# A change to a kernel

A Trainium2 kernel in raw Bass. Each change is traced through the code before it is run; then its result is given, and at the end why.

## The inputs

From the reference program:

~~~python
kernel_name = 'mk_seq_postln_d1_jaxref_r8_19f16a'
~~~

The reference program's inputs, by name, type and shape:

~~~text
L0_attn_x: float32 [8, 1024, 128]
L0_attn_w_q: float32 [128, 128]
L0_attn_b_q: float32 [128]
L0_attn_w_k: float32 [128, 128]
L0_attn_b_k: float32 [128]
L0_attn_w_v: float32 [128, 128]
L0_attn_b_v: float32 [128]
L0_attn_w_out: float32 [128, 128]
L0_attn_b_out: float32 [128]
L0_ffn_Wr: float32 [128, 16]
L0_ffn_br: float32 [16]
L0_ffn_W1: float32 [16, 128, 128]
L0_ffn_b1: float32 [16, 128]
L0_ffn_g1: float32 [16, 128]
L0_ffn_be1: float32 [16, 128]
L0_ffn_W2: float32 [16, 128, 128]
L0_ffn_b2: float32 [16, 128]
~~~

## The kernel

This version passes the check below. Parts that the changes do not touch are left out, as marked.

~~~python
from contextlib import ExitStack
import concourse.bass as bass
from concourse import mybir
F32 = mybir.dt.float32
F32R = mybir.dt.float32r
BF16 = mybir.dt.bfloat16
I32 = mybir.dt.int32
U32 = mybir.dt.uint32
ALU = mybir.AluOpType
ACT = mybir.ActivationFunctionType
AX = mybir.AxisListType
P = 128
EPS = 1e-5
def wait(engine, sem, value):
    if isinstance(value, int) and value <= 0:
        return
    engine.wait_ge(sem, value)
class Chain:
    def __init__(self, engine, sem):
        self.engine, self.sem, self.base, self.steps = engine, sem, 0, 0
    def then(self, instruction):
        instruction.then_inc(self.sem, 1)
        self.steps += 1
    def sync(self, behind=0):
        wait(self.engine, self.sem, self.base + self.steps - behind)
    def enter(self, per_iteration, i):
        self.outer, self.per = self.base + self.steps, per_iteration
        self.base, self.steps = self.outer + i * per_iteration, 0
    def leave(self, iterations):
        assert self.steps == self.per, self.steps
        self.base, self.steps = self.outer + iterations * self.per, 0
# ... lines 32 to 40 left out
def walk_groups(engine, groups, step, lead, tail, enter=None, leave=None):
# ... lines 42 to 53 left out
def post_ln_moe_layer(nc, x, w_q, b_q, w_k, b_k, w_v, b_v, w_out, b_out,
                      w_r, b_r, w_1, b_1, g_1, be_1, w_2, b_2, out):
    NB, S, D = x.shape
    E = w_r.shape[1]
    H = w_1.shape[2]
    N = NB * S
    TILES = S // P
    CHUNK = 4
    CHUNKS = NB * TILES // CHUNK
    CW = CHUNK * P
    KT = S // P
    assert D == P and H == P and TILES == 2 * CHUNK and NB % 2 == 0
    SCALE = float(D) ** -0.5
    REGION = N + P
    ROW = D + 4
# ... lines 69 to 71 left out
    with ExitStack() as ctx, ExitStack() as late:
        def sb(name, shape, dt=F32, stack=None):
            return (stack or ctx).enter_context(nc.sbuf_tensor(name, shape, dt))
        def sem(name):
            return ctx.enter_context(nc.semaphore(name))
        routed = nc.dram_tensor("routed_rows", [E * REGION, ROW], F32).ap()
        chosen = nc.dram_tensor("expert_rows", [2 * N, D], F32).ap()
        x_v = x.rearrange("n (p j) d -> n p j d", p=P)
        out_v = out.rearrange("n (p c j) d -> n c p j d", p=P, c=2)
        chosen_v = chosen.rearrange("(n p c j k) d -> n c p j k d", n=NB, p=P, c=2, k=2)
        ident = sb("ident", [P, P])
# ... lines 83 to 89 left out
        ones = sb("ones", [P, P])
        x1_all = sb("x1_all", [P, CHUNKS, CHUNK, D])
        g_rows = sb("g_rows", [E, 2, H])
        g_cols = sb("g_cols", [P, 2, E])
        minus_half = sb("minus_half", [P, CHUNK])
        region_start = sb("region_start", [P, E])
        pad_row = sb("pad_row", [P, ROW])
        base = sb("base", [P, 2, E])
# ... lines 98 to 103 stand in the diff
        tab = sb("tab", [P, 8, E])
        tab_i = sb("tab_i", [P, E], I32)
        per_tile = sb("per_tile", [P, 2, E])
        per_tile2 = sb("per_tile2", [P, 2, E])
        tile_cols = sb("tile_cols", [P, 4])
        expert_cols = sb("expert_cols", [P, 2, P])
        expert_of_tile = sb("expert_of_tile", [P, 2 * P])
        with ExitStack() as early:
            def sb1(name, shape, dt=F32):
                return sb(name, shape, dt, early)
            w_rows = [sb1(f"w_rows{i}", [P, D]) for i in range(4)]
            wT = sb1("wT", [P, 2, D])
            woutT = sb1("woutT", [P, D])
            wvo = sb1("wvo", [P, D])
            bq = sb1("bq", [P, 1])
            bk = sb1("bk", [P, 1])
            bv = sb1("bv", [P, 1])
            bv_cols = sb1("bv_cols", [P, P])
            bout_bc = sb1("bout_bc", [P, D])
            bvo_bc = sb1("bvo_bc", [P, D])
# ... lines 124 to 129 left out
            x_tok = [sb1(f"x_tok{i}", [P, TILES, D]) for i in range(2)]
            xT = sb1("xT", [P, S])
            qkT_hi = [[sb1(f"{n}T_hi{i}", [P, S], F32R) for n in "qk"] for i in range(2)]
            qkT_lo = [[sb1(f"{n}T_lo{i}", [P, S], F32R) for n in "qk"] for i in range(2)]
# ... lines 134 to 141 left out
            summed = sb1("summed", [P, CHUNK, D])
            x1 = [sb1(f"x1_{i}", [P, CHUNK, ROW]) for i in range(2)]
# ... lines 144 to 158 left out
        def sb2(name, shape, dt=F32):
            return sb(name, shape, dt, late)
# ... lines 161 to 163 left out
        normed = [sb2(f"normed{i}", [P, CHUNK, H]) for i in range(2)]
        actT = [sb2(f"actT{i}", [P, CW]) for i in range(2)]
        row_out = [sb2(f"row_out{i}", [P, CHUNK, D]) for i in range(2)]
        is_second = sb2("is_second", [P, CHUNK])
        dest_f = sb2("dest_f", [P, CHUNK])
        gate_part = sb2("gate_part", [P, 3, CHUNK])
        dest = [sb2(f"dest{i}", [P, CHUNK], U32) for i in range(4)]
# ... lines 171 to 191 stand in the diff
             "mask_ready exp_ready rank_ready rank_taken place_ready pad_ready pad_in "
             "table_pe table_ready pool_const cols_ready").split()]
        x_in = [sem(f"x_in{i}") for i in range(2)]
        res_in = [sem(f"res_in{i}") for i in range(2)]
        scattered = [sem(f"scattered{i}") for i in range(2)]
        x1_kept = sem("x1_kept")
        rows_in = [sem(f"rows_in{i}") for i in range(4)]
        (in_turned, inT_ready, hidden_ready, ev_ready, er_ready, normed_ready, norm_turned,
         actT_ready, result_ready) = [sem(n) for n in (
             "in_turned inT_ready hidden_ready ev_ready er_ready normed_ready norm_turned "
             "actT_ready result_ready").split()]
# ... lines 203 to 212 stand in the diff
        def expert_registers(engine, name, groups):
            return [engine.alloc_register(f"{name}{i}") for i in range(CHUNK * groups)]
        def load_experts(engine, registers, group):
            n = len(registers)
            engine.load(registers, tile_table[0:1, bass.ds(group * CHUNK, n)])
# ... lines 218 to 234 stand in the diff
            sp.dma_start(b2_row[:], b_2.rearrange("(a e) h -> a e h", a=1)).then_inc(expert_in, 16)
            def batch(n, p, load=True):
                for c in range(2):
                    wait(sp, attn_taken, 2 * n + c - 1)
                    sp.dma_start(x_res[c][:], x_v[n][:, CHUNK * c:CHUNK * (c + 1), :]).then_inc(res_in[c], 16)
                if load:
                    wait(sp, proj_filled, 8 * n + 2)
                    sp.dma_start(x_tok[p][:], x_v[n + 2]).then_inc(x_in[p], 16)
# ... lines 243 to 251 left out
            for e0 in range(0, E, 4):
                sp.load(ends, base_i[0:1, e0:e0 + 4])
                for i, r in enumerate(ends):
                    e = e0 + i
                    start = sp.snap(r, min_val=e * REGION, max_val=e * REGION + N)
                    sp.dma_start(routed[bass.ds(start, P), :], pad_row[:]).then_inc(pad_in, 16)
            sp.wait_ge(table_ready, 1)
            sp.wait_ge(pad_in, 16 * E)
            for c in range(2):
                sp.wait_ge(scattered[c], 16 * 2 * CHUNK * (CHUNKS // 2))
            row_registers = [sp.alloc_register(f"row{i}") for i in range(CHUNK)]
            def rows(g):
# ... lines 264 to 266 left out
                wait(sp, in_turned, g.number - 3)
                wait(sp, ev_ready, g.number - 3)
                for t, r in enumerate(row_registers):
                    row = sp.snap(r, min_val=0, max_val=E * REGION - P)
                    sp.dma_start(row_in[g.quarter][:, t, :],
                                 routed[bass.ds(row, P), :]).then_inc(rows_in[g.quarter], 16)
# ... lines 273 to 275 left out
            def pair_rows(n, c):
                wait(sp, pair_mixed, 2 * n + c - 1)
                sp.dma_start(pair[c][:], chosen_v[n][c]).then_inc(pair_in[c], 16)
            def store(n, c):
                sp.wait_ge(final_ready, 2 * n + c + 1)
                sp.dma_start(out_v[n][c], final[c][:]).then_inc(final_out[c], 16)
# ... lines 282 to 292 left out
            for c in range(2):
                sp.wait_ge(final_out[c], 16 * NB)
        @block.gpsimd
        def _(pool):
            def hold():
                pool.sem_inc(pool_held, 1)
            pool.iota(iota_i[:, 0:P], [[1, P]], base=0, channel_multiplier=0).then_inc(iota_done, 1)
            pool.iota(iota_i[:, P:P + 1], [[1, 1]], base=0, channel_multiplier=1).then_inc(iota_done, 1)
            pool.memset(minus_half[:], -0.5).then_inc(pool_const, 1)
            pool.memset(ones_h[:], 1.0).then_inc(pool_const, 1)
            pool.memset(pad_row[:], 0.0).then_inc(pool_const, 1)
            pool.memset(x1[0][:], 0.0).then_inc(pool_const, 1)
            pool.memset(x1[1][:], 0.0).then_inc(pool_const, 1)
            pool.wait_ge(pool_const, 5)
# ... lines 307 to 312 stand in the diff
                for t in range(CHUNK):
                    for s in range(2):
                        pool.indirect_dma_start(
# ... lines 316 to 326 stand in the diff
                if g.within(GROUPS):
                    pool.wait_ge(ev_ready, g.number + 1)
                    wait(pool, normed_ready, g.number - 1)
                    pool.tensor_tensor(rstd[:, g.parity, :], var[:, g.parity, :], minus_half[:],
                                       ALU.pow).then_inc(er_ready, 1)
                g = g.ahead(-2)
                if g.within(GROUPS):
                    pool.wait_ge(result_taken, g.number + 1)
                    hold()
                    for t in range(CHUNK):
                        pool.indirect_dma_start(
                            chosen, bass.IndirectOffsetOnAxis(ap=dest[g.quarter][:, t:t + 1], axis=0),
                            row_out[g.parity][:, t, :], None, bounds_check=2 * N - 1,
                            oob_is_err=False).then_inc(delivered[g.parity], 16)
            walk_groups(pool, GROUPS, expert_step, 0, 2)
            def mix(k, n, c):
                pool.wait_ge(pair_in[c], 16 * (n + 1))
# ... lines 344 to 368 stand in the diff
            pe.wait_ge(ident_ready, 1)
# ... lines 370 to 401 stand in the diff
                wait(pe, probs_ready, s - 1)
                q = slice(j * P, (j + 1) * P)
                for h in range(2):
                    k = slice(h * CW, (h + 1) * CW)
                    mm = three_passes(scores[j % 2][:, h, :], qkT_hi[p][0][:, q], qkT_lo[p][0][:, q],
                                      qkT_hi[p][1][:, k], qkT_lo[p][1][:, k])
                mm.then_inc(scores_ready, 1)
            def turn(s, j):
                pe.wait_ge(probs_ready, s + 1)
                for h in range(2):
                    wait(pe, pT_ready, 2 * (s - 1) + h + 1)
                    for t in range(4):
                        k = 4 * h + t
                        mm = pe.transpose(turned[:, h, t * P:(t + 1) * P],
                                          probs[j % 2][:, k * P:(k + 1) * P], ident[:])
                    mm.then_inc(turned_ready, 1)
            def weigh(C, c, vp, r):
                if r == 0:
                    pe.wait_ge(pT_ready, 8 * (C + 1))
                    wait(pe, attnT_copied, C)
                for k in (2 * r, 2 * r + 1):
                    mm = pe.matmul(value_sum[:], v[vp][:, k, :], pT[c][:, k, :], start=(k == 0), stop=(k == KT - 1))
                if r == 3:
                    mm.then_inc(values_ready, 1)
            def turn_back(C):
                pe.wait_ge(attnT_copied, C + 1)
                for t in range(CHUNK):
                    mm = pe.transpose(work[:, t * P:(t + 1) * P], attnT[:, t * P:(t + 1) * P], ident[:])
                mm.then_inc(attn_ready, 1)
            def turn_x1(C, c):
                pe.wait_ge(x1_ready, C + 1)
                for t in range(CHUNK):
                    mm = pe.transpose(work[:, t * P:(t + 1) * P], x1[c][:, t, 0:D], ident[:])
                mm.then_inc(x1_turned, 1)
            def router(C):
                pe.wait_ge(x1T_ready, C + 1)
                for t in range(CHUNK):
                    mm = pe.matmul(work[:, t * E:(t + 1) * E], x1T[:, t * P:(t + 1) * P], wr_sb[:],
                                   start=True, stop=True)
                mm.then_inc(logits_ready, 1)
            def rank_picks(C):
# ... lines 443 to 445 left out
                for t in range(CHUNK):
                    after = CHUNK - t
                    mm = pe.matmul(work[:, (t + 1) * E:(CHUNK + 1) * E].rearrange("p (t e) -> p t e", t=after),
                                   ones_h[:], picked_h[:, t:t + 1, :].to_broadcast([P, after, E]),
                                   start=False, stop=(t == CHUNK - 1))
                mm.then_inc(rank_ready, 1)
            def route(C, c, r):
                if r == 0 and live(C - 2):
                    turn_back(C - 2)
                if r == 1 and live(C - 3):
                    rank_picks(C - 3)
                if r == 2 and live(C - 2):
                    turn_x1(C - 2, c)
                if r == 3 and live(C - 2):
                    router(C - 2)
            def work_free(C, r):
                if r == 0:
                    wait(pe, logits_taken, C - 2)
                if r == 1:
                    wait(pe, attn_taken, C - 1)
                if r == 2:
                    wait(pe, rank_taken, C - 2)
                if r == 3:
                    wait(pe, x1T_ready, C - 1)
            def batch(n, m, p, score_next=True, project_next=True):
                for j in range(TILES):
# ... lines 472 to 476 left out
                    elif score_next:
                        pe.wait_ge(proj_taken, 8 * (n + 1) + 6)
                        score(s + 1, 1 - p, 0)
                    if project_next:
                        if isinstance(n, int):
                            pe.wait_ge(proj_taken, 8 * (n + 1) + j)
                        work_free(C, r)
                        project(n + 1, m + p, 1 - p, j)
                    if live(C - 1):
                        if r == 0 and c == 1:
                            pe.wait_ge(proj_taken, 8 * (n + 1))
                        weigh(C - 1, 1 - c, (1 - p) if c == 0 else p, r)
                    if project_next:
                        if live(C - 2):
                            pe.wait_ge(proj_taken, 8 * (n + 1) + j + 1)
                    else:
# ... lines 493 to 503 stand in the diff
                batch(2 * i + 2, i + 1, 0)
                batch(2 * i + 3, i + 1, 1)
            batch(NB - 2, NB // 2 - 1, 0)
            batch(NB - 1, NB // 2 - 1, 1, score_next=False, project_next=False)
            for C in (CHUNKS, CHUNKS + 1):
                for r in range(4):
                    if C == CHUNKS:
# ... lines 511 to 514 left out
            rank_picks(CHUNKS - 1)
            pe.wait_ge(cols_ready, 2)
            for i in range(4):
                mm = pe.matmul(work[0:1, i * P:(i + 1) * P], tile_cols[:, i:i + 1], ident[:], start=True, stop=True)
            mm.then_inc(table_pe, 1)
            pe.wait_ge(cols_ready, 4)
            for i in range(2):
# ... lines 522 to 527 stand in the diff
                wait(pe, inT_ready, g.number - 1)
                for t in range(CHUNK):
                    mm = pe.transpose(scores[g.parity][:, 0, t * P:(t + 1) * P], row_in[g.quarter][:, t, 0:D], ident[:])
                mm.then_inc(in_turned, 1)
            def first_product(g, experts):
                p = g.parity
                pe.wait_ge(inT_ready, g.number + 1)
                wait(pe, ev_ready, g.number - 1)
                for t in range(CHUNK):
                    mm = pe.matmul(scores[p][:, 1, t * H:(t + 1) * H], inT[p][:, t * P:(t + 1) * P],
                                   w1_sb[:, bass.ds(experts[t], 1), :], start=True, stop=True)
                mm.then_inc(hidden_ready, 1)
            def turn_hidden(g):
                p = g.parity
                pe.wait_ge(normed_ready, g.number + 1)
                for t in range(CHUNK):
                    mm = pe.transpose(turned[:, p, t * P:(t + 1) * P], normed[p][:, t, :], ident[:])
                mm.then_inc(norm_turned, 1)
            def second_bias(g, experts):
                wait(pe, result_taken, g.number - 1)
# ... lines 548 to 551 left out
            def second_product(g, experts):
                pe.wait_ge(actT_ready, g.number + 1)
                dst = (value_sum, work)[g.parity]
                for t in range(CHUNK):
                    mm = pe.matmul(dst[:, t * D:(t + 1) * D], actT[g.parity][:, t * P:(t + 1) * P],
                                   w2_sb[:, bass.ds(experts[t], 1), :], start=False, stop=(t == CHUNK - 1))
                mm.then_inc(result_ready, 1)
# ... lines 559 to 577 left out
                if last.within(GROUPS):
                    second_product(last, experts_last)
            walk_groups(pe, GROUPS, expert_step, 2, 1)
# ... lines 581 to 597 stand in the diff
                wait(act, turned_ready, 2 * (s - 1))
                act.activation(probs[j % 2][:], scores[j % 2][:].rearrange("p a b -> p (a b)"), ACT.Exp,
                               bias=minus_max[:, j % 2:j % 2 + 1],
                               accum_out=total[:, zp * TILES + j:zp * TILES + j + 1]).then_inc(probs_ready, 1)
            def take_turned(s, C, c, r):
                if r == 0:
                    wait(act, values_ready, C - 1)
                for h in range(2):
                    act.wait_ge(turned_ready, 2 * s + h + 1)
                    act.copy(pT[c][:, 4 * h:4 * h + 4, r * P:(r + 1) * P],
                             turned[:, h, :].rearrange("p (k q) -> p k q", k=4)).then_inc(pT_ready, 1)
            def copy_values(C):
# ... lines 610 to 625 stand in the diff
                for j in range(TILES):
                    c, r = j // CHUNK, j % CHUNK
                    s, C = TILES * n + j, 2 * n + c
                    take_turned(s, C, c, r)
                    if project_next:
                        project(n + 1, 1 - p, j)
                    if j < TILES - 1:
# ... lines 633 to 639 stand in the diff
            batch(0, 0)
            batch(1, 1)
            with act.Fori(0, BATCH_LOOPS) as i:
                batch(2 * i + 2, 0)
                batch(2 * i + 3, 1)
            batch(NB - 2, 0)
# ... lines 646 to 653 stand in the diff
            def take_rows(g):
                act.wait_ge(in_turned, g.number + 1)
                wait(act, hidden_ready, g.number - 1)
                act.copy(inT[g.parity][:], scores[g.parity][:, 0, :]).then_inc(inT_ready, 1)
            def gelu(g, experts):
                p = g.parity
                act.wait_ge(norm_turned, g.number + 1)
                for t in range(CHUNK):
                    a = act.activation(actT[p][:, t * P:(t + 1) * P], turned[:, p, t * P:(t + 1) * P], ACT.Gelu,
                                       bias=g_cols[:, 1, bass.ds(experts[t], 1)],
                                       scale=g_cols[:, 0, bass.ds(experts[t], 1)])
                a.then_inc(actT_ready, 1)
            def weigh_results(g):
# ... lines 667 to 672 left out
                for t in range(CHUNK):
                    a = act.activation(row_out[p][:, t, :], src[:, t * D:(t + 1) * D], ACT.Copy,
                                       scale=gate[g.quarter][:, t:t + 1])
                a.then_inc(result_taken, 1)
            def expert_step(g):
# ... lines 678 to 680 left out
                if last.within(GROUPS):
                    gelu(last, load_experts(act, registers, last.number))
# ... lines 683 to 700 stand in the diff
            then, sync = chain.then, chain.sync
            def hold():
                dve.sem_inc(dve_held, 1)
            dve.wait_ge(iota_done, 2)
# ... lines 705 to 708 left out
            dve.tensor_scalar(ident[:], column[:], partition[:, 0:1], None, ALU.is_equal).then_inc(ident_ready, 1)
            then(dve.tensor_scalar(before[:], column[:], partition[:, 0:1], None, ALU.is_gt))
            then(dve.memset(ones[:], 1.0))
            then(dve.memset(picked_h[:], 0.0))
            then(dve.tensor_scalar(region_start[:], expert_ids[:], float(REGION), None, ALU.mult))
            sync()
            then(dve.tensor_copy(base[:, 0, :], region_start[:]))
            for c in range(2):
# ... lines 717 to 753 stand in the diff
                dve.wait_ge(scores_ready, s + 1)
                dve.tensor_reduce(minus_max[:, j % 2:j % 2 + 1], scores[j % 2][:], AX.XY, ALU.max,
                                  negate=True).then_inc(max_ready, 1)
            def attention_rows(C, c, zp, k):
# ... lines 758 to 769 left out
                for t in range(CHUNK):
                    then(dve.bn_stats(stats[:, 0, t, :], summed[:, t, :]))
                sync()
                hold()
# ... lines 774 to 779 stand in the diff
                dve.wait_ge(logits_ready, C + 1)
                dve.tensor_tensor(logits[:], work[:, 0:CHUNK * E].rearrange("p (t e) -> p t e", t=CHUNK),
                                  br_bc[:].rearrange("p (a e) -> p a e", a=1).to_broadcast([P, CHUNK, E]),
                                  ALU.add).then_inc(logits_taken, 1)
                dve.wait_ge(logits_taken, C + 1)
                hold()
# ... lines 786 to 804 left out
                dve.tensor_tensor(picked_h[:, 0:CHUNK, :], picked[:, 0], picked[:, 1], ALU.add).then_inc(mask_ready, 1)
            def take_ranks(C, c):
                dve.wait_ge(rank_ready, C + 1)
                then(dve.tensor_tensor(base[:, 1 - c, :], base[:, c, :], work[:, CHUNK * E:(CHUNK + 1) * E], ALU.add))
                dve.tensor_tensor(rank[:], work[:, 0:CHUNK * E].rearrange("p (t e) -> p t e", t=CHUNK),
                                  base[:, c:c + 1, :].to_broadcast([P, CHUNK, E]), ALU.add).then_inc(rank_taken, 1)
            def place_rows(C, c):
# ... lines 812 to 829 left out
                sync(behind=1)
                then(dve.tensor_scalar(gate_sum[:, 2, :], gate_sum[:, 2, :], 1e-9, None, ALU.max))
                then(dve.tensor_scalar(row_ids[:, c, :], row_ids[:, c, :], 2.0 * S, None, ALU.add))
                sync(behind=1)
                then(dve.reciprocal(gate_sum[:, 3, :], gate_sum[:, 2, :]))
                sync()
# ... lines 836 to 848 stand in the diff
                if r == 1 and live(C - 2):
# ... lines 850 to 858 stand in the diff
                for j in range(TILES):
                    c, r = j // CHUNK, j % CHUNK
# ... lines 861 to 863 left out
                        maximum(s + 1, j + 1)
                    elif score_next:
# ... lines 866 to 879 stand in the diff
            batch(NB - 2, 0)
            batch(NB - 1, 1, score_next=False, project_next=False)
# ... lines 882 to 888 stand in the diff
            sync()
            end = base[:, 0, :]
            dve.tensor_copy(base_i[:], end).then_inc(pad_ready, 1)
            count, count_i = tab[:, 0, :], tab_i
            then(dve.tensor_tensor(count, end, region_start[:], ALU.subtract))
            sync()
            then(dve.tensor_scalar(count, count, float(P - 1), None, ALU.add))
# ... lines 896 to 937 left out
            for i in range(2):
                dve.tensor_scalar(expert_cols[:, i, :], ones[:], tile_cols[:, i:i + 1], None,
                                  ALU.mult).then_inc(cols_ready, 1)
            dve.wait_ge(table_pe, 1)
            dve.tensor_copy(tile_table[:], work[0:1, :]).then_inc(table_ready, 1)
# ... lines 943 to 948 stand in the diff
                p, q = g.parity, g.quarter
                dve.wait_ge(hidden_ready, g.number + 1)
                wait(dve, normed_ready, g.number - 1)
                for t in range(CHUNK):
                    then(dve.tensor_tensor(hidden[p][:, t, :], scores[p][:, 1, t * H:(t + 1) * H],
                                           b1_bc[:, bass.ds(experts[t], 1), :].rearrange("p a h -> p (a h)"), ALU.add))
# ... lines 955 to 974 left out
                dve.tensor_scalar(var[:, p, :], mean_var[:, p, :, 1], EPS, None, ALU.add).then_inc(ev_ready, 1)
                sync()
                dve.tensor_tensor(gate[q][:], gate_part[:, 0, :], gate_part[:, 2, :], ALU.add).then_inc(gate_ready, 1)
            def norm_rows(g):
                p = g.parity
                dve.wait_ge(er_ready, g.number + 1)
                wait(dve, norm_turned, g.number - 1)
# ... lines 982 to 990 left out
                if g.within(GROUPS):
                    hidden_rows(g, experts)
# ... lines 993 to 1020 stand in the diff
def kernel(**inputs):
    import numpy as _np
# ... lines 1023 to 1036 left out
~~~

## The check

Each version is built for the chip and then run in the instruction-level simulator with its race detector on. The run must end, and the outputs must be finite and agree with the reference within bounds. A version can fail by a data race, a semaphore race, a deadlock, NaN or inf, wrong values, a read of memory that it has not written, or a refusal by the build. The simulator fills memory that was never written with NaN and refuses most reads of bytes that still belong to an earlier tile.

## Change 1, to the kernel above

~~~diff
--- before.py
+++ after.py
@@ -98,6 +98,8 @@
         base_i = sb("base_i", [P, E], I32)
         tile_table = sb("tile_table", [1, 4 * P], I32)
         var = sb("var", [P, 2, CHUNK])
+        minus_mean = sb("minus_mean", [P, 2, CHUNK])
+        shift = sb("shift", [P, 2, CHUNK])
         rstd = sb("rstd", [P, 2, CHUNK])
         stats = sb("stats", [P, 2, CHUNK, 6])
         mean_var = sb("mean_var", [P, 2, CHUNK, 2])
@@ -171,21 +173,18 @@
         gate = [sb2(f"gate{i}", [P, CHUNK]) for i in range(4)]
         pair = [sb2(f"pair{i}", [P, CHUNK, 2, D]) for i in range(2)]
         mixed = [sb2(f"mixed{i}", [P, CHUNK, D]) for i in range(2)]
-        total_row = [sb2(f"total_row{i}", [P, CHUNK, D]) for i in range(2)]
-        shift = sb2("shift", [P, 2, CHUNK])
-        minus_mean = sb2("minus_mean", [P, 2, CHUNK])
         final = [sb2(f"final{i}", [P, CHUNK, D]) for i in range(2)]
         scores = [ctx.enter_context(nc.psum_tensor(f"scores{i}", [P, 2, 512], F32)) for i in range(2)]
         turned = ctx.enter_context(nc.psum_tensor("turned", [P, 2, 512], F32))
         value_sum = ctx.enter_context(nc.psum_tensor("value_sum", [P, 512], F32))
         work = ctx.enter_context(nc.psum_tensor("work", [P, 512], F32))
-        (weights_in, consts_in, expert_in, iota_done, ident_ready, setup_pe, setup_dve,
+        (weights_in, consts_in, expert_in, gains_in, iota_done, ident_ready, setup_pe, setup_dve,
          proj_filled, proj_split, proj_taken, scores_ready, max_ready, probs_ready, turned_ready,
          pT_ready, values_ready, attnT_copied, attn_ready, attn_taken,
          var_ready, rstd_ready, x1_ready, x1_turned, x1T_ready, logits_ready, logits_taken,
          mask_ready, exp_ready, rank_ready, rank_taken, place_ready, pad_ready, pad_in,
          table_pe, table_ready, pool_const, cols_ready) = [sem(n) for n in (
-             "weights_in consts_in expert_in iota_done ident_ready setup_pe setup_dve "
+             "weights_in consts_in expert_in gains_in iota_done ident_ready setup_pe setup_dve "
              "proj_filled proj_split proj_taken scores_ready max_ready probs_ready turned_ready "
              "pT_ready values_ready attnT_copied attn_ready attn_taken "
              "var_ready rstd_ready x1_ready x1_turned x1T_ready logits_ready logits_taken "
@@ -203,10 +202,16 @@
         result_taken, gate_ready = sem("result_taken"), sem("gate_ready")
         delivered = [sem(f"delivered{i}") for i in range(2)]
         pair_in = [sem(f"pair_in{i}") for i in range(2)]
-        pair_mixed, fv_ready, fr_ready, final_ready = [sem(n) for n in "pair_mixed fv_ready fr_ready final_ready".split()]
+        pair_mixed, fv_ready, fr_ready, shift_ready, final_ready = [
+            sem(n) for n in "pair_mixed fv_ready fr_ready shift_ready final_ready".split()]
         final_out = [sem(f"final_out{i}") for i in range(2)]
         dve_chain, dve_held, pool_held = sem("dve_chain"), sem("dve_held"), sem("pool_held")
         BATCH_LOOPS = (NB - 4) // 2
+        def projection_bank(n, j):
+            if isinstance(n, int) and n == 0:
+                return (turned[:, 0, :], turned[:, 1, :], scores[0][:, 0, :], scores[0][:, 1, :],
+                        scores[1][:, 0, :], scores[1][:, 1, :])[j % 6]
+            return work
         def live(chunk):
             return not isinstance(chunk, int) or chunk >= 0
         block = ctx.enter_context(nc.Block())
@@ -218,17 +223,17 @@
             return [engine.snap(r, min_val=0, max_val=E - 1) for r in registers]
         @block.sync
         def _(sp):
-            sp.dma_start(x_tok[0][:], x_v[0]).then_inc(x_in[0], 16)
             for i, w in enumerate((w_q, w_k, w_v, w_out)):
                 sp.dma_start(w_rows[i][:], w).then_inc(weights_in, 16)
+            sp.dma_start(x_tok[0][:], x_v[0]).then_inc(x_in[0], 16)
             for dst, b in ((bq, b_q), (bk, b_k), (bv, b_v)):
                 sp.dma_start(dst[:], b.rearrange("(d a) -> d a", a=1)).then_inc(consts_in, 16)
             sp.dma_start(bout_bc[:], b_out.rearrange("(a d) -> a d", a=1).to_broadcast([P, D])).then_inc(consts_in, 16)
             sp.dma_start(wr_sb[:], w_r).then_inc(consts_in, 16)
             sp.dma_start(br_bc[:], b_r.rearrange("(a d) -> a d", a=1).to_broadcast([P, E])).then_inc(consts_in, 16)
+            sp.dma_start(g_rows[:, 0, :], g_1).then_inc(gains_in, 16)
+            sp.dma_start(g_rows[:, 1, :], be_1).then_inc(gains_in, 16)
             sp.dma_start(x_tok[1][:], x_v[1]).then_inc(x_in[1], 16)
-            sp.dma_start(g_rows[:, 0, :], g_1).then_inc(expert_in, 16)
-            sp.dma_start(g_rows[:, 1, :], be_1).then_inc(expert_in, 16)
             sp.dma_start(w1_sb[:], w_1.rearrange("e i h -> i e h")).then_inc(expert_in, 16)
             sp.dma_start(w2_sb[:], w_2.rearrange("e i h -> i e h")).then_inc(expert_in, 16)
             sp.dma_start(b1_bc[:], b_1.rearrange("(a e) h -> a e h", a=1).to_broadcast([P, E, H])).then_inc(expert_in, 16)
@@ -307,6 +312,12 @@
             def scale(C):
                 pool.wait_ge(var_ready, C + 1)
                 pool.tensor_tensor(rstd[:, 0, :], var[:, 0, :], minus_half[:], ALU.pow).then_inc(rstd_ready, 1)
+                pool.wait_ge(rstd_ready, 2 * C + 1)
+                pool.tensor_tensor(shift[:, 0, :], minus_mean[:, 0, :], rstd[:, 0, :], ALU.mult).then_inc(rstd_ready, 1)
+            def keep(C, c):
+                pool.wait_ge(x1_ready, C + 1)
+                pool.tensor_copy(x1_all[:, bass.ds(C, 1), :, :].rearrange("p a t d -> p (a t) d"),
+                                 x1[c][:, :, 0:D]).then_inc(x1_kept, 1)
             def scatter(C, c):
                 pool.wait_ge(place_ready, C + 1)
                 hold()
@@ -316,11 +327,14 @@
                             routed, bass.IndirectOffsetOnAxis(ap=place[c][:, s, t:t + 1], axis=0),
                             x1[c][:, t, :], None).then_inc(scattered[c], 16)
             scale(0)
+            keep(0, 0)
             with pool.Fori(0, CHUNKS // 2 - 1) as i:
                 for c in range(2):
                     scale(2 * i + c + 1)
+                    keep(2 * i + c + 1, 1 - c)
                     scatter(2 * i + c, c)
             scale(CHUNKS - 1)
+            keep(CHUNKS - 1, 1)
             scatter(CHUNKS - 2, 0)
             scatter(CHUNKS - 1, 1)
             def expert_step(g):
@@ -344,25 +358,20 @@
                 wait(pool, fv_ready, k - 1)
                 pool.tensor_tensor(mixed[c][:], pair[c][:, :, 0, :], pair[c][:, :, 1, :],
                                    ALU.add).then_inc(pair_mixed, 1)
-            def scale(k, c):
+            def final_scale(k, c):
                 pool.wait_ge(fv_ready, k + 1)
                 wait(pool, final_ready, k - 1)
                 pool.tensor_tensor(rstd[:, c, :], var[:, c, :], minus_half[:], ALU.pow).then_inc(fr_ready, 1)
-                pool.wait_ge(fr_ready, 2 * k + 1)
-                pool.tensor_tensor(shift[:, c, :], minus_mean[:, c, :], rstd[:, c, :],
-                                   ALU.mult).then_inc(fr_ready, 1)
-            def pair_of_chunks(n):
-                mix(2 * n + 1, n, 1)
-                scale(2 * n, 0)
-                mix(2 * n + 2, n + 1, 0)
-                scale(2 * n + 1, 1)
-            mix(0, 0, 0)
-            pair_of_chunks(0)
+            for k in range(4):
+                mix(k, k // 2, k % 2)
+                if k >= 2:
+                    final_scale(k - 2, k % 2)
             with pool.Fori(0, NB - 2) as i:
-                pair_of_chunks(i + 1)
-            mix(2 * NB - 1, NB - 1, 1)
-            scale(2 * NB - 2, 0)
-            scale(2 * NB - 1, 1)
+                for c in range(2):
+                    mix(2 * i + 4 + c, i + 2, c)
+                    final_scale(2 * i + 2 + c, c)
+            for c in range(2):
+                final_scale(2 * NB - 2 + c, c)
         @block.tensor
         def _(pe):
             pe.wait_ge(weights_in, 64)
@@ -370,32 +379,37 @@
             for i, src in enumerate((0, 1, 3)):
                 mm = pe.transpose(work[:, i * P:(i + 1) * P], w_rows[src][:], ident[:])
             mm.then_inc(setup_pe, 1)
-            pe.wait_ge(setup_dve, 1)
-            pe.matmul(value_sum[:, 0:D], w_rows[2][:], woutT[:], start=True, stop=True)
-            pe.matmul(value_sum[:, D:2 * D], bv_cols[:], woutT[:], start=True, stop=True)
-            pe.wait_ge(expert_in, 96)
-            for i in range(2):
-                mm = pe.transpose(value_sum[:, 2 * D + i * E:2 * D + (i + 1) * E], g_rows[:, i, :], ident[0:E, 0:E])
-            mm.then_inc(setup_pe, 1)
-            pe.wait_ge(setup_dve, 4)
+            def values_setup():
+                pe.wait_ge(setup_dve, 2)
+                pe.matmul(value_sum[:, 0:D], w_rows[2][:], woutT[:], start=True, stop=True)
+                pe.matmul(value_sum[:, D:2 * D], bv_cols[:], woutT[:], start=True, stop=True)
+                pe.wait_ge(gains_in, 32)
+                for i in range(2):
+                    mm = pe.transpose(value_sum[:, 2 * D + i * E:2 * D + (i + 1) * E], g_rows[:, i, :],
+                                      ident[0:E, 0:E])
+                mm.then_inc(setup_pe, 1)
+                pe.wait_ge(setup_dve, 5)
             def three_passes(dst, a_hi, a_lo, b_hi, b_lo, start=True, stop=True):
                 pe.matmul(dst, a_hi, b_hi, start=start, stop=False)
                 pe.matmul(dst, a_hi, b_lo, start=False, stop=False)
                 return pe.matmul(dst, a_lo, b_hi, start=False, stop=stop)
             def project(n, m, p, j):
+                bank = projection_bank(n, j)
                 h = j % 2
                 cols = slice(h * CW, (h + 1) * CW)
                 if j < 2:
                     pe.wait_ge(x_in[p], 16 * (m + 1))
                     for t in range(CHUNK):
-                        mm = pe.transpose(work[:, t * P:(t + 1) * P], x_tok[p][:, h * CHUNK + t, :], ident[:])
+                        mm = pe.transpose(bank[:, t * P:(t + 1) * P], x_tok[p][:, h * CHUNK + t, :], ident[:])
                 elif j < 6:
                     k = (j - 2) // 2
                     pe.wait_ge(proj_taken, 8 * n + 2)
-                    mm = pe.matmul(work[:], wT[:, k, :], xT[:, cols], start=True, stop=True)
+                    if isinstance(n, int) and n == 0:
+                        pe.wait_ge(setup_dve, 1)
+                    mm = pe.matmul(bank[:], wT[:, k, :], xT[:, cols], start=True, stop=True)
                 else:
                     for t in range(CHUNK):
-                        mm = pe.matmul(work[:, t * D:(t + 1) * D],
+                        mm = pe.matmul(bank[:, t * D:(t + 1) * D],
                                        xT[:, h * CW + t * P:h * CW + (t + 1) * P], wvo[:], start=True, stop=True)
                 mm.then_inc(proj_filled, 1)
             def score(s, p, j):
@@ -493,11 +507,12 @@
                         work_free(C, r)
                     route(C, c, r)
             for j in range(TILES):
-                if j:
-                    pe.wait_ge(proj_taken, j)
+                if j == 6:
+                    values_setup()
                 project(0, 0, 0, j)
+            pe.wait_ge(proj_taken, 6)
+            score(0, 0, 0)
             pe.wait_ge(proj_taken, 8)
-            score(0, 0, 0)
             batch(0, 0, 0)
             batch(1, 0, 1)
             with pe.Fori(0, BATCH_LOOPS) as i:
@@ -522,6 +537,7 @@
                 mm = pe.matmul(value_sum[:, i * P:(i + 1) * P], expert_cols[:, i, :], ident[:], start=True, stop=True)
             mm.then_inc(table_pe, 1)
             pe.wait_ge(table_ready, 1)
+            pe.wait_ge(expert_in, 64)
             registers = expert_registers(pe, "expert", 3)
             def turn_rows(g):
                 pe.wait_ge(rows_in[g.quarter], 16 * CHUNK * (g.fours + 1))
@@ -581,17 +597,18 @@
         @block.scalar
         def _(act):
             act.preload_act_table(ACT.Exp)
-            act.wait_ge(setup_dve, 4)
             def project(n, p, j):
-                h = j % 2
+                h, bank = j % 2, projection_bank(n, j)
                 cols = slice(h * CW, (h + 1) * CW)
                 if j < 6:
                     act.wait_ge(proj_filled, 8 * n + j + 1)
                 if j < 2:
-                    act.copy(xT[:, cols], work[:]).then_inc(proj_taken, 1)
+                    act.copy(xT[:, cols], bank[:]).then_inc(proj_taken, 1)
                 elif j < 6:
                     k = (j - 2) // 2
-                    act.activation(qkT_hi[p][k][:, cols], work[:], ACT.Identity,
+                    if isinstance(n, int) and n == 0:
+                        act.wait_ge(setup_dve, 2)
+                    act.activation(qkT_hi[p][k][:, cols], bank[:], ACT.Identity,
                                    bias=(bq, bk)[k][:, 0:1]).then_inc(proj_split, 1)
             def exponent(s, j, zp):
                 act.wait_ge(max_ready, s + 1)
@@ -610,16 +627,23 @@
                 act.wait_ge(values_ready, C + 1)
                 wait(act, attn_ready, C)
                 act.copy(attnT[:], value_sum[:]).then_inc(attnT_copied, 1)
-            def route(C, c, r):
+            def normalise(C, c, k):
+                act.wait_ge(rstd_ready, 2 * C + 2)
+                wait(act, scattered[c], 16 * 2 * CHUNK * k)
+                for t in range(CHUNK):
+                    a = act.activation(x1[c][:, t, 0:D], summed[:, t, :], ACT.Identity,
+                                       bias=shift[:, 0, t:t + 1], scale=rstd[:, 0, t:t + 1])
+                a.then_inc(x1_ready, 1)
+            def route(C, c, r, k):
                 if r == 1 and live(C - 3):
                     act.wait_ge(mask_ready, C - 2)
                     act.activation(expd[:], shifted[:], ACT.Exp).then_inc(exp_ready, 1)
+                if r == 1 and live(C - 2) and k is not None:
+                    normalise(C - 2, c, k)
                 if r == 2 and live(C - 2):
                     act.wait_ge(x1_turned, C - 1)
                     wait(act, logits_ready, C - 2)
                     act.copy(x1T[:], work[:]).then_inc(x1T_ready, 1)
-                    act.copy(x1_all[:, bass.ds(C - 2, 1), :, :].rearrange("p a t d -> p (a t) d"),
-                             x1[c][:, :, 0:D]).then_inc(x1_kept, 1)
                 if r == 3 and live(C - 1) and (not isinstance(C, int) or C <= CHUNKS):
                     copy_values(C - 1)
             def batch(n, p, score_next=True, project_next=True):
@@ -633,7 +657,7 @@
                         exponent(s + 1, j + 1, p)
                     elif score_next:
                         exponent(s + 1, 0, 1 - p)
-                    route(C, c, r)
+                    route(C, c, r, n - 1)
             for j in range(TILES):
                 project(0, 0, j)
             exponent(0, 0, 0)
@@ -646,8 +670,8 @@
             batch(NB - 1, 1, score_next=False, project_next=False)
             for C in (CHUNKS, CHUNKS + 1):
                 for r in range(4):
-                    route(C, C % 2, r)
-            route(CHUNKS + 2, 0, 1)
+                    route(C, C % 2, r, NB - 1)
+            route(CHUNKS + 2, 0, 1, None)
             act.preload_act_table(ACT.Gelu)
             act.wait_ge(table_ready, 1)
             registers = expert_registers(act, "expert", 1)
@@ -683,18 +707,18 @@
                 if g.ahead(2).within(GROUPS):
                     take_rows(g.ahead(2))
             walk_groups(act, GROUPS, expert_step, 2, 2)
-            def normalise(k, n, c):
-                act.wait_ge(fr_ready, 2 * k + 2)
+            def final_rows(k, n, c):
+                act.wait_ge(shift_ready, k + 1)
                 wait(act, final_out[c], 16 * n)
                 for t in range(CHUNK):
-                    a = act.activation(final[c][:, t, :], total_row[c][:, t, :], ACT.Identity,
-                                       bias=shift[:, c, t:t + 1], scale=rstd[:, c, t:t + 1])
+                    a = act.activation(final[c][:, t, :], x1_all[:, bass.ds(k, 1), t, :].rearrange("p a d -> p (a d)"),
+                                       ACT.Identity, bias=shift[:, c, t:t + 1], scale=rstd[:, c, t:t + 1])
                 a.then_inc(final_ready, 1)
             for c in range(2):
-                normalise(c, 0, c)
+                final_rows(c, 0, c)
             with act.Fori(0, NB - 1) as i:
                 for c in range(2):
-                    normalise(2 * i + 2 + c, i + 1, c)
+                    final_rows(2 * i + 2 + c, i + 1, c)
         @block.vector
         def _(dve):
             chain = Chain(dve, dve_chain)
@@ -717,37 +741,36 @@
                 for t in range(CHUNK):
                     then(dve.tensor_scalar(row_ids[:, c, t:t + 1], partition[:], 2.0 * TILES,
                                            2.0 * (CHUNK * c + t), ALU.mult, ALU.add))
-            dve.wait_ge(pool_const, 5)
-            then(dve.memset(pad_row[:, D:D + 1], 2.0 * N))
-            then(dve.memset(pad_row[:, D + 1:D + 2], -1.0))
-            dve.wait_ge(consts_in, 96)
-            then(dve.tensor_scalar(bq[:], bq[:], SCALE, None, ALU.mult))
-            then(dve.tensor_scalar(bv_cols[:], ones[:], bv[:, 0:1], None, ALU.mult))
+            sync()
             dve.wait_ge(setup_pe, 1)
             then(dve.tensor_scalar(wT[:, 0, :], work[:, 0:D], SCALE, None, ALU.mult))
             then(dve.tensor_copy(wT[:, 1, :], work[:, D:2 * D]))
             dve.tensor_copy(woutT[:], work[:, 2 * D:3 * D]).then_inc(setup_dve, 1)
-            dve.wait_ge(setup_pe, 2)
-            dve.tensor_copy(wvo[:], value_sum[:, 0:D]).then_inc(setup_dve, 1)
-            dve.tensor_tensor(bvo_bc[:], value_sum[:, D:2 * D], bout_bc[:], ALU.add).then_inc(setup_dve, 1)
-            dve.tensor_copy(g_cols[:], value_sum[:, 2 * D:2 * D + 2 * E].rearrange("p (a e) -> p a e", a=2))\
-                .then_inc(setup_dve, 1)
-            dve.wait_ge(setup_dve, 4)
-            sync()
+            dve.wait_ge(consts_in, 96)
+            then(dve.tensor_scalar(bq[:], bq[:], SCALE, None, ALU.mult))
+            dve.tensor_scalar(bv_cols[:], ones[:], bv[:, 0:1], None, ALU.mult).then_inc(setup_dve, 1)
+            sync()
+            def take_values_setup():
+                dve.wait_ge(setup_pe, 2)
+                dve.tensor_copy(wvo[:], value_sum[:, 0:D]).then_inc(setup_dve, 1)
+                dve.tensor_tensor(bvo_bc[:], value_sum[:, D:2 * D], bout_bc[:], ALU.add).then_inc(setup_dve, 1)
+                dve.tensor_copy(g_cols[:], value_sum[:, 2 * D:2 * D + 2 * E].rearrange("p (a e) -> p a e", a=2))\
+                    .then_inc(setup_dve, 1)
+                dve.wait_ge(setup_dve, 5)
             def project(n, p, j):
-                h = j % 2
+                h, bank = j % 2, projection_bank(n, j)
                 cols = slice(h * CW, (h + 1) * CW)
                 if 2 <= j < 6:
                     k = (j - 2) // 2
                     dve.wait_ge(proj_split, 4 * n + j - 1)
-                    dve.scalar_tensor_tensor(out=qkT_lo[p][k][:, cols], in0=work[:], scalar=(bq, bk)[k][:, 0:1],
+                    dve.scalar_tensor_tensor(out=qkT_lo[p][k][:, cols], in0=bank[:], scalar=(bq, bk)[k][:, 0:1],
                                              in1=qkT_hi[p][k][:, cols].bitcast(F32), op0=ALU.add,
                                              op1=ALU.subtract).then_inc(proj_taken, 1)
                 elif j >= 6:
                     dve.wait_ge(proj_filled, 8 * n + j + 1)
                     wait(dve, values_ready, 2 * (n - 2) + 2)
                     dve.tensor_tensor(v[p][:, h * CHUNK:(h + 1) * CHUNK, :],
-                                      work[:].rearrange("p (t d) -> p t d", t=CHUNK),
+                                      bank[:].rearrange("p (t d) -> p t d", t=CHUNK),
                                       bvo_bc[:].rearrange("p (a d) -> p a d", a=1).to_broadcast([P, CHUNK, D]),
                                       ALU.add).then_inc(proj_taken, 1)
             def maximum(s, j):
@@ -774,6 +797,7 @@
                 for t in range(CHUNK):
                     then(dve.bn_aggr(mean_var[:, 0, t, :], stats[:, 0, t, :]))
                 sync()
+                then(dve.tensor_scalar(minus_mean[:, 0, :], mean_var[:, 0, :, 0], -1.0, None, ALU.mult))
                 dve.tensor_scalar(var[:, 0, :], mean_var[:, 0, :, 1], EPS, None, ALU.add)\
                     .then_inc(var_ready, 1)
             def pick_experts(C, c):
@@ -836,13 +860,6 @@
                 dve.tensor_tensor(x1[c][:, :, D + 2:D + 4], gate_p[:],
                                   gate_sum[:, 3, :].rearrange("p (t a) -> p t a", a=1).to_broadcast([P, CHUNK, 2]),
                                   ALU.mult).then_inc(place_ready, 1)
-            def normalise(C, c, k):
-                dve.wait_ge(rstd_ready, C + 1)
-                wait(dve, scattered[c], 16 * 2 * CHUNK * k)
-                for t in range(CHUNK):
-                    a = dve.tensor_scalar(x1[c][:, t, 0:D], summed[:, t, :], mean_var[:, 0, t, 0:1],
-                                          rstd[:, 0, t:t + 1], ALU.subtract, ALU.mult)
-                a.then_inc(x1_ready, 1)
             def route_before(C, c, r, zp, k):
                 if r == 0 and live(C - 3):
                     pick_experts(C - 3, 1 - c)
@@ -850,9 +867,7 @@
                     attention_rows(C - 2, c, zp, k)
                 if r == 2 and live(C - 3):
                     take_ranks(C - 3, 1 - c)
-            def route_after(C, c, r, k):
-                if r == 1 and live(C - 2):
-                    normalise(C - 2, c, k)
+            def route_after(C, c, r):
                 if r == 2 and live(C - 3):
                     place_rows(C - 3, 1 - c)
             def batch(n, p, score_next=True, project_next=True):
@@ -866,14 +881,19 @@
                         maximum(s + 1, 0)
                     if project_next:
                         project(n + 1, 1 - p, j)
-                    route_after(C, c, r, n - 1)
+                    route_after(C, c, r)
             for j in range(TILES):
+                if j == 6:
+                    take_values_setup()
                 project(0, 0, j)
             maximum(0, 0)
+            dve.wait_ge(pool_const, 5)
+            then(dve.memset(pad_row[:, D:D + 1], 2.0 * N))
+            then(dve.memset(pad_row[:, D + 1:D + 2], -1.0))
             batch(0, 0)
             batch(1, 1)
             with dve.Fori(0, BATCH_LOOPS) as i:
-                chain.enter(4 * 36, i)
+                chain.enter(4 * 37, i)
                 batch(2 * i + 2, 0)
                 batch(2 * i + 3, 1)
             chain.leave(BATCH_LOOPS)
@@ -882,7 +902,7 @@
             for C in (CHUNKS, CHUNKS + 1):
                 for r in range(4):
                     route_before(C, C % 2, r, 1, NB - 1)
-                    route_after(C, C % 2, r, NB - 1)
+                    route_after(C, C % 2, r)
             pick_experts(CHUNKS - 1, 1)
             take_ranks(CHUNKS - 1, 1)
             place_rows(CHUNKS - 1, 1)
@@ -943,6 +963,7 @@
             dve.wait_ge(table_pe, 2)
             then(dve.tensor_copy(expert_of_tile[:], value_sum[:, 0:2 * P]))
             dve.wait_ge(table_ready, 1)
+            dve.wait_ge(expert_in, 64)
             sync()
             registers = expert_registers(dve, "expert", 1)
             def hidden_rows(g, experts):
@@ -993,28 +1014,42 @@
             per_step = 3 * CHUNK + 6
             walk_groups(dve, GROUPS, expert_step, 0, 1,
                         enter=lambda i: chain.enter(4 * per_step, i), leave=chain.leave)
+            def final_rows(k):
+                return x1_all[:, bass.ds(k, 1), :, :].rearrange("p a t d -> p (a t) d")
             def final_statistics(k, c):
                 dve.wait_ge(pair_mixed, k + 1)
+                then(dve.tensor_tensor(final_rows(k), mixed[c][:], final_rows(k), ALU.add))
+                sync()
+                hold()
+                rows = final_rows(k)
+                for t in range(CHUNK):
+                    then(dve.bn_stats(stats[:, c, t, :], rows[:, t, :]))
+                sync()
+                hold()
+                for t in range(CHUNK):
+                    then(dve.bn_aggr(mean_var[:, c, t, :], stats[:, c, t, :]))
+                wait(dve, fr_ready, k - 1)
+                sync()
+                dve.tensor_scalar(var[:, c, :], mean_var[:, c, :, 1], EPS, None, ALU.add).then_inc(fv_ready, 1)
+                wait(dve, shift_ready, k - 1)
+                then(dve.tensor_scalar(minus_mean[:, c, :], mean_var[:, c, :, 0], -1.0, None, ALU.mult))
+            def final_shift(k, c):
+                dve.wait_ge(fr_ready, k + 1)
                 wait(dve, final_ready, k - 1)
-                residual = x1_all[:, bass.ds(k, 1), :, :].rearrange("p a t d -> p (a t) d")
-                then(dve.tensor_tensor(total_row[c][:], mixed[c][:], residual, ALU.add))
-                sync()
-                for t in range(CHUNK):
-                    then(dve.bn_stats(stats[:, c, t, :], total_row[c][:, t, :]))
-                sync()
-                hold()
-                for t in range(CHUNK):
-                    then(dve.bn_aggr(mean_var[:, c, t, :], stats[:, c, t, :]))
-                sync()
-                then(dve.tensor_scalar(minus_mean[:, c, :], mean_var[:, c, :, 0], -1.0, None, ALU.mult))
-                dve.tensor_scalar(var[:, c, :], mean_var[:, c, :, 1], EPS, None, ALU.add).then_inc(fv_ready, 1)
-            for c in range(2):
-                final_statistics(c, c)
-            with dve.Fori(0, NB - 1) as i:
+                sync(behind=0)
+                dve.tensor_tensor(shift[:, c, :], minus_mean[:, c, :], rstd[:, c, :], ALU.mult).then_inc(shift_ready, 1)
+            for k in range(4):
+                if k >= 2:
+                    final_shift(k - 2, k % 2)
+                final_statistics(k, k % 2)
+            with dve.Fori(0, NB - 2) as i:
                 chain.enter(2 * (2 * CHUNK + 2), i)
                 for c in range(2):
-                    final_statistics(2 * i + 2 + c, c)
-            chain.leave(NB - 1)
+                    final_shift(2 * i + 2 + c, c)
+                    final_statistics(2 * i + 4 + c, c)
+            chain.leave(NB - 2)
+            for c in range(2):
+                final_shift(2 * NB - 2 + c, c)
 _INS = ["L0_attn_x", "L0_attn_w_q", "L0_attn_b_q", "L0_attn_w_k", "L0_attn_b_k", "L0_attn_w_v", "L0_attn_b_v",
         "L0_attn_w_out", "L0_attn_b_out", "L0_ffn_Wr", "L0_ffn_br", "L0_ffn_W1", "L0_ffn_b1", "L0_ffn_g1",
         "L0_ffn_be1", "L0_ffn_W2", "L0_ffn_b2"]
~~~

### Trace

1. Hunks in order.
- `minus_mean` and `shift` move to the outer stack, and `total_row` goes.
- New semaphores `gains_in` and `shift_ready`; `projection_bank` spreads batch 0 over six PSUM banks.
- SP: weights come before x, and gains leave `expert_in`.
- Pool: `scale` adds shift, `keep` copies x1 into `x1_all`, and the final phase becomes `final_scale`.
- PE: `values_setup` is delayed, the per-j `proj_taken` waits go, and there is a new `expert_in` wait.
- ACT: `normalise` arrives from DVE, the `x1_all` copy leaves, and `final_rows` reads `x1_all`.
- DVE: setup is reordered, `minus_mean` added, chain count 4*37, and the final phase adds in place with `final_shift`.

2. Setup counts. `setup_dve` goes 1 at woutT, 2 at bv_cols, then 3, 4, 5. PE's first `wT` matmul waits for 1; both wT writes precede woutT on DVE, whose queue the Trainium skill's PSUM page calls strict FIFO. ACT waits for 2, and scaled `bq` precedes that increment. Does `bv_cols` read `ones` early? The `sync()` after row_ids covers the memset. `bk` arrives by `consts_in` 96 before value 2. Those reads are ordered.

3. Banks of batch 0. j=0,1 use turned halves; j=2,3 scores[0]; j=4,5 scores[1]; j=6,7 turned again. The tensors take 2+2+2+1+1 = 8 banks. ACT on j=3 while DVE reads j=2 touches different banks. Can j=6 overwrite turned[0] while ACT reads it? PE passed `proj_taken` 2 at j=2. Can the 2 come from others? DVE's first increment needs `proj_split` 1, which needs the j=2 matmul, itself behind 2. No mixed meeting of that wait exists.

4. `score(0,0,0)` after `proj_taken` 6 writes both scores[0] banks. Value 6 covers DVE's reads through j=5, and ACT's reads precede them. The j=6,7 evacuations are in turned; `pe.wait_ge(proj_taken, 8)` precedes batch(0), hence `turn`. `work` is next written by project(1) after 8, long after DVE took wT/woutT.

5. `values_setup` cycle? PE waits for `setup_dve` 5 at j=6; DVE reaches `take_values_setup` after projects 2 to 5, which need only ACT splits and `setup_dve` 2. PE raises `setup_pe` to 2 before its wait for 5. Gains are 2*16 = 32, matching `gains_in`. The remaining expert loads are w1, w2, b1, b2, so 64, waited on by PE and DVE. ACT's g_cols read follows `table_ready`, raised by DVE after g_cols. No cycle appears.

6. Moved pad memsets. DVE waits for `pool_const` 5 before batch(0). ACT's new write to x1[c] follows Pool's `rstd_ready`, raised after Pool's own wait for 5. Both orders hold.

7. Steady state, C=2. DVE writes minus_mean then var, raising `var_ready` to 3; Pool makes rstd (`rstd_ready` 5), waits 2*2+1=5, makes shift (6); ACT waits for 2*2+2=6. The waited FIFO instruction is later than minus_mean on DVE. ACT waits for scattered[0] of 128*k with k=1: eight DMAs of 16 for chunk 0. Pool issued scatter(0) before scale(2), so no cycle. For the tail C=CHUNKS, k=NB-1 counts earlier uses of x1[0] exactly.

8. Did DVE lose protection for `summed`? ACT now reads it. DVE's next attention_rows needs `attn_ready` from turn_back(C+1); PE issues that after turn_x1(C), which waited for `x1_ready` C+1. The wait at the head of attention_rows is in left-out lines. PE is the producer of its input, so `summed` cannot be formed sooner.

9. DVE also lost the `scattered` wait while place_rows writes x1's tail columns and `place`. pick_experts waits for `logits_ready` C+1; PE's router follows x1T, turn_x1, `x1_ready`, and ACT's scattered wait. The chain closes transitively. rstd/shift reuse at C+1 sits behind `var_ready` C+2, which is after the same `x1_ready`.

10. `keep`: [P,4,128] on both sides, SBUF only, so Pool may do it. Could ACT's write at C+2 overtake keep(C)? It needs `rstd_ready` of scale(C+2), a later Pool instruction; each Q7 core takes instructions in turn and completion needs all eight. Later DVE reads of `x1_all` come behind `pair_mixed`, also later on Pool. `x1_kept` still gets one increment per chunk.

11. Chain counts. Main loop: one added `then` per chunk, four chunks, 4*36+4 = 4*37. Final: 1+4+4+1 = 10 = 2*CHUNK+2 per chunk, doubled for two. The asserts match.

12. Final phase, first trips. DVE: stat 0, 1, shift 0, stat 2, shift 1, stat 3. Pool: mix 0, 1, 2, scale 0, mix 3, scale 1. mix 2 waits for `fv_ready` 1; shift 0 for `fr_ready` 1; stat 2 for `pair_mixed` 3. Middle k=4: stat 4 writes var[0] after `fr_ready` 3, and minus_mean[0] after shift 2 with `shift_ready` 3. scale 4 waits for `final_ready` 3, so rstd[0] was read by ACT. Last loop trip i=NB-3 reaches mix 2NB-1, followed by scales 2NB-2 and 2NB-1. ACT's `x1_all` read waits for `shift_ready` k+1, behind the synced add.

13. Could SP block this? Pool now needs mix(k+2) before scale(k), where formerly mix(k+1) sufficed. `store(n,c)` waits for final k; if SP issued it before pair_rows(n+1,c), a cycle would form. That order stands in left-out lines. pair_rows(n+1,c) waits only for `pair_mixed` 2n+c+1, so prefetching it first is possible. Printed lines do not show a cycle.

14. SBUF: two 32-byte tensors per partition move outward while two 2 KiB `total_row` tensors go, so growth is negligible.

15. Weighing: no printed line yields a fault. The riskiest new access is ACT reading `summed`, closed by PE's `x1_ready` wait before the next `attn_ready`. The remaining doubt is SP's unseen final order. The forecast is a pass.

Verdict before the run: it passes the check (chance of passing: 79 in 100).

### Result

The version passed the check.

## Why change 1 passed

A near version failed with a semaphore race:

~~~text
SemaphoreRace: The program ends on core 0 but no engine of the core is ordered after these semaphore increments. Wait for each on core 0 before the program ends (a plain Pool drain also waits for Pool's own DMAs):
  semaphore $102 expert_in: SP (I-69) (incremented it to 64)
~~~

From that version to this one:

~~~diff
--- before.py
+++ after.py
@@ -538,4 +538,5 @@
             mm.then_inc(table_pe, 1)
             pe.wait_ge(table_ready, 1)
+            pe.wait_ge(expert_in, 64)
             registers = expert_registers(pe, "expert", 3)
             def turn_rows(g):
@@ -963,4 +964,5 @@
             then(dve.tensor_copy(expert_of_tile[:], value_sum[:, 0:2 * P]))
             dve.wait_ge(table_ready, 1)
+            dve.wait_ge(expert_in, 64)
             sync()
             registers = expert_registers(dve, "expert", 1)
~~~

The near version breaks at the loading of the expert weights. The old `pe.wait_ge(expert_in, 96)` in setup covered six loads (6*16). The change moves two of them to `gains_in`, waited for as 32 in `values_setup`, and deletes the 96 wait. Four loads stay on `expert_in`: `w1_sb`, `w2_sb`, `b1_bc` and `b2_row`, 4*16 = 64.

Two new `wait_ge(expert_in, 64)` lines cover them. PE's stands before the products that read `w1_sb` and `w2_sb`, and DVE's before `hidden_rows` reads `b1_bc`. `gains_in` does not imply these loads: it counts only the two gains loads, which SP issues before them.

The near version differs only by those two lines. Its message says that no engine is ordered after `expert_in`, incremented to 64, when the program ends. That end-of-program rule comes from the message. The message names no data pair. A version with only one of the waits is not run. In the kernel before the change, the 96 wait protected PE, and `setup_pe` 2, raised after it, carried the order to DVE.

On a chip. No chip run of this version is shown, and a pass in the simulator leaves that open.

The trace in hindsight. The forecast was right. Step 5 decided it: it recounted gains as 32 and the four remaining loads as 64, and named the PE and DVE waits. It did not say that they replace the deleted 96 wait, and step 15 ranked `summed` as the riskiest access instead. Steps 8 and 9 lean on the unprinted head of `attention_rows`, and step 13 on SP's unprinted final order. The pass settles in the simulator that this order does not deadlock with Pool needing mix(k+2) before scale(k), and that no race was reported on `summed`, `rstd` or `shift`.

To carry over. When loads are split off a shared DMA semaphore and its old wait is removed, recount both totals and find, for every load left on it, a full-count wait that orders each reading engine.
